# A change to a kernel

A Trainium2 kernel in raw Bass. Each change is traced through the code before it is run; then its result is given, and at the end why.

## The inputs

From the reference program:

~~~python
kernel_name = 'mk_flamingo_gated_d1_seqx_r4_825e32'
~~~

The reference program's inputs, by name, type and shape:

~~~text
x: float32 [4, 512, 512]
ctx_1024: float32 [4, 512, 256]
g_xattn: float32 [1]
g_ffn: float32 [1]
L0_xattn_Wq: float32 [128, 256]
L0_xattn_bq: float32 [128]
L0_xattn_Wk: float32 [128, 256]
L0_xattn_bk: float32 [128]
L0_ffn_W_up: float32 [2048, 512]
L0_ffn_W_gate: float32 [2048, 512]
L0_ffn_W_down: float32 [512, 2048]
~~~

## The kernel

This version passes the check below. Parts that the changes do not touch are left out, as marked.

~~~python
from contextlib import ExitStack
import concourse.bass as bass
from concourse import mybir
def gated_block_kernel(nc, x, xT, first, ctxT, wqkT, wugT, wdT, x1_dram, out):
    F32, F16, BF16 = mybir.dt.float32, mybir.dt.float16, mybir.dt.bfloat16
    ALU, ACT, AX = mybir.AluOpType, mybir.ActivationFunctionType, mybir.AxisListType
    P = 128
    NB, ROWS, DM = x.shape
    NC = ctxT.shape[2]
    KD = DM // P
    NT = ROWS // P
    NE = wdT.shape[1]
    WCOLS = NE * KD * P
    NABS = 4
    ACOLS = WCOLS // NABS
    NU = NE // 2
    NN = 2 * NU
    UC = 2 * KD * P
    LN_EPS, Q_EPS = 1e-5, 1e-8
    NWARM = 6
    FW = first.shape[2]
    XS = 2.0 ** 8
    HS = 2.0 ** -5
    MAGIC = 1.5 * 2.0 ** 23
# ... lines 25 to 27 left out
    with stack:
        def sb(name, shape, dt=F32):
            return stack.enter_context(nc.sbuf_tensor(name, shape, dt))
        def sem(name):
            return stack.enter_context(nc.semaphore(name))
# ... lines 33 to 46 left out
        NG = NB * NT
        small = sb("small", [P, 200])
        used = [0]
        def cut(n):
            used[0] += n
            return small[:, used[0] - n:used[0]]
# ... lines 53 to 72 left out
        pair = [stack.enter_context(nc.psum_tensor(f"pair{j}", [P, 1024], F32)) for j in range(4)]
        bank = [pair[j // 2][:, (j % 2) * 512:(j % 2 + 1) * 512] for j in range(8)]
# ... lines 75 to 105 left out
        s_c = {c: sem(f"s_c{c}") for c in ("11", "12", "22")}
        s_silu = {c: sem(f"s_silu{c}") for c in ("11", "12", "21", "22")}
        s_mul = {c: sem(f"s_mul{c}") for c in ("11", "12", "21", "22")}
        s_hi = {c: sem(f"s_hi{c}") for c in ("11", "12", "21", "22")}
        s_lo = {c: sem(f"s_lo{c}") for c in ("11", "12", "21", "22")}
        SUMS = ("S1", "S2", "S3", "S4")
        s_sh = {c: sem(f"s_sh{c}") for c in SUMS}
        s_shi = {c: sem(f"s_shi{c}") for c in SUMS}
        s_slo = {c: sem(f"s_slo{c}") for c in SUMS}
        s_tw, s_fin, s_ef = sem("s_tw"), sem("s_fin"), sem("s_ef")
        s_half = sem("s_half")
        s_dt, s_ev, s_shift = sem("s_dt"), sem("s_ev"), sem("s_shift")
        A11, A12, A21, A22, S1, S2, S4, S3 = range(8)
        T_ORDER = ("B11", "B21", "T3", "T1", "T2", "B22", "T4")
        T_ORDER_B = ("T3", "B11", "B21", "T1", "T2", "B22", "T4")
        PIECES = ("T3",)
        P_OF = {"B11": 1, "B21": 2, "T1": 5, "T2": 6, "B22": 3, "T3": 7, "T4": 4}
        T_BLK = {"B11": 0, "B21": 1, "B22": 2, "T1": 3, "T2": 4, "T3": 5, "T4": 6}
        HSLOT = {"11": 0, "12": 1, "21": 2, "22": 3}
        LAST_D = NN - 4
        FIN = ([(j, t) for j, first in ((1, 0), (1, 2), (6, 0), (5, 0), (7, 0), (2, 0), (3, 0), (4, 0)) for t in (first, first + 1)] +
               [(j, t) for j in (5, 2, 6, 3, 7, 4) for t in (2, 3)])
        OPERAND = {1: "11", 2: "21", 3: "S4", 4: "22", 5: "S1", 6: "S2", 7: "S3"}
        WEIGHT = {1: (0, 0), 2: (1, 0), 3: (1, 1), 4: "T4", 5: "T1", 6: "T2", 7: "T3"}
        TARGET = {1: (0, 0), 2: (0, 0), 3: (0, 1), 4: (1, 0), 5: (1, 1), 6: (0, 1), 7: (1, 1)}
        def t_done(n, blk):
            return T_ORDER.index(blk) + 1 if n < NU else 7 + T_ORDER_B.index(blk) + 1
        def x_tile(b, i):
            return x_sb[:, (b * NT + i) * DM:(b * NT + i + 1) * DM]
        def y_tile(b, i):
            return x_tile(b % 2, i)
        def rows(ap):
            return ap.rearrange("p (h n) -> p h n", h=2)
        def xn_tile(b, i):
            return xf[:, b * NT * DM:(b + 1) * NT * DM].rearrange("p (h n) -> p h n", h=2)[:, :, i * 256:(i + 1) * 256]
        def xf_half(b, h):
            return in_tiles(xf[:, (2 * b + h) * 1024:(2 * b + h + 1) * 1024])
        def in_tiles(block):
            return block.rearrange("p (i n) -> p i n", i=NT)
        def xb_block(lo, blk):
            return (xb_hi, xb_lo)[lo][:, T_BLK[blk] * 1024:(T_BLK[blk] + 1) * 1024]
        def d_tb_done(n, blk):
            return 32 if n < NU else 32 + 2 * NT * 16 if blk in PIECES else 64
        def f16_half(block, h):
            return in_tiles(block.bitcast(F16)[:, h * 1024:(h + 1) * 1024])
# ... lines 151 to 166 left out
        def at_batch(b):
            return at_sb[b % 2].rearrange("p (k m) -> p k m", k=KD)
        def pt_bank(b, i):
            return (ps_pt[0], ps_pt[1], ps_e[0], ps_e[1])[i] if b == 0 else ps_pt[i % 2]
        def e_bank(b, i):
            return (ps_x if b == 0 and i >= 2 else ps_e)[i % 2]
        def p_rows(b, i):
            if b == 0 and i >= 2:
                return at_sb[1][:, (i % 2) * DM:(i % 2 + 1) * DM]
            return p_sb[i % 2]
        def xt_tile(i):
            return xt_flat[:, i * KD * P:(i + 1) * KD * P].rearrange("p (k t) -> p k t", k=KD)
        def w_unit(m, u):
            return w_sb[:, m * WCOLS + u * UC:m * WCOLS + (u + 1) * UC]
        def a_unit(m, u):
            return wbf[:, m, u * 2 * UC:u * 2 * UC + UC]
        def a_blk(u, a):
            return wbf[:, :, u * 2 * UC + a * 256:u * 2 * UC + (a + 1) * 256]
        def h_part(n, c, lo):
            o = (HSLOT[c] + 4 * lo) * 512
            return h_ring[n % 4][:, o:o + 512]
        def sum_f32(c):
            return xf[:, 4096 + SUMS.index(c) * 512:4096 + (SUMS.index(c) + 1) * 512]
        def sum_part(n, c, lo):
            if c == "S1":
                return h_part(n, "12", lo)
            k = ((n - LAST_D) * 3 + SUMS.index(c) - 1) * 2 + lo
            for home, size in ((xt_flat, 8), (xf[:, 6144:8192], 8), (t3_flat, 4), (early, 4)):
                if k < size:
                    return home[:, k * 256:(k + 1) * 256].bitcast(F16)
                k -= size
        def hidden(n, c, lo):
            return h_part(n, c, lo) if c in HSLOT else sum_part(n, c, lo)
        def hidden_ready(n, c):
            return (s_lo[c], n + 1) if c in HSLOT else (s_slo[c], n - LAST_D + 1)
        def last_td(r, c):
            view = t_d[:, 8 * DM:16 * DM].rearrange("p (u r c n) -> p u r c n", u=4, r=2, c=2)
            return view[:, :, r, c, :]
        def last_t(blk):
            m, u = {"T1": (0, 0), "T2": (0, 4), "T3": (1, 0), "T4": (1, 4)}[blk]
            units = wbf[:, m, :].rearrange("p (u c) -> p u c", u=NU)
            return units[:, u:u + 4, A21 * 256:(A21 + 1) * 256]
        def fin_done(j, t):
            return FIN.index((j, t)) + 1
        def fin_bank(j, t):
            return bank[{1: (0, 1, 6, 7), 6: (0, 1, 6, 7), 7: (0, 1, 6, 7), 4: (0, 1, 6, 7),
                         5: (2, 3, 2, 3), 3: (2, 3, 2, 3), 2: (4, 5, 4, 5)}[j][t]][:, 0:256]
        def fin_rows(j, t):
            b, c = TARGET[j]
            return y_tile(b, t)[:, c * 256:(c + 1) * 256]
        def cb(n, c):
            return cbuf[c][n % len(cbuf[c])]
        def d_half_done(n, c):
            return n - 4 - n % 2 + (1 if c in ("12", "22") else 0) + 1
        def hold(eng, s, value):
            eng.wait_ge(s, value)
            eng.nop(nofuse=True)
        block = stack.enter_context(nc.Block())
        @block.sync
        def _(sp):
            def load_ctx(b):
                if b > 1:
                    sp.wait_ge(s_proj, 2 * (b - 1))
                sp.dma_start(ctx_sb, ctxT[b].rearrange("p c r -> p (c r)")).then_inc(d_ctx[b], 16)
            def load_x(b):
                sp.dma_start(x_sb[:, b * NT * DM:(b + 1) * NT * DM].rearrange("p (i n) -> p i n", i=NT),
                             x[b].rearrange("(i p) n -> p i n", p=P)).then_inc(d_x[b], 16)
            def load_xt(b, i):
                if b > 0:
                    sp.wait_ge(s_xm, (b - 1) * NT + i + 1)
                sp.dma_start(xt_tile(i), xT[b, i]).then_inc(d_xt[i], 16)
            def load_ug(m, c):
                sp.dma_start(w_sb[:, m * WCOLS + c * ACOLS:m * WCOLS + (c + 1) * ACOLS],
                             wugT[m][:, c * ACOLS:(c + 1) * ACOLS]).then_inc(d_w[m][c], 16)
            def down_cols(c):
                return wdT.rearrange("p e n -> p (e n)")[:, c * ACOLS:(c + 1) * ACOLS]
            def load_down(c):
                if c >= 2:
                    sp.wait_ge(s_abs, 2 * NABS + c)
                sp.dma_start(xf[:, (2 if c == 0 else 3) * ACOLS:(3 if c == 0 else 4) * ACOLS],
                             down_cols(c)).then_inc(d_w[2][c], 16)
            for c in range(NC):
                sp.dma_start(first_sb[:, c, :], first[:, c, :]).then_inc(d_first[c], 16)
            load_ctx(1)
            sp.dma_start(wqk[:, :, :, :], wqkT).then_inc(d_qk, 16)
# ... lines 252 to 272 left out
            def spill(g):
                sp.wait_ge(s_x1, g + 1)
                sp.dma_start(x1_dram[g // NT - 2, g % NT], x_tile(g // NT, g % NT)).then_inc(d_spill, 16)
            def stage_down(c):
                if c == 0:
                    sp.wait_ge(s_xm, NG)
                elif c == 1:
                    sp.wait_ge(s_td, 4)
                else:
                    sp.wait_ge(s_tda, c - 1)
                sp.dma_start(xt_flat[:, :], down_cols(c)).then_inc(d_dw, 16)
# ... lines 284 to 324 left out
            for blk in ("B11", "B21", "T1", "T2", "B22", "T3", "T4"):
                transpose_block(NU, blk)
            def store(b, i):
                sp.wait_ge(s_ev, 24 + b * NT + i + 1)
                return sp.dma_start(out[b, i * P:(i + 1) * P, :], y_tile(b, i))
            for b in range(2):
                for i in range(NT):
                    store(b, i).then_inc(d_half[b], 16)
                sp.wait_ge(d_half[b], 16 * NT)
                sp.wait_ge(d_spill, 16 * 8)
                sp.dma_start(x_sb[:, b * NT * DM:(b + 1) * NT * DM].rearrange("p (i n) -> p i n", i=NT),
                             x1_dram[b].rearrange("i p n -> p i n")).then_inc(d_re[b], 16)
            for b, t, j in ((2, 0, 3), (2, 1, 3), (3, 0, 4), (3, 1, 4), (2, 2, 3), (2, 3, 3), (3, 2, 4)):
                sp.wait_ge(s_ef, fin_done(j, t))
                sp.dma_start(out[b, t * P:(t + 1) * P, :], y_tile(b, t)).then_inc(d_out, 16)
            for c in (1, 0):
                sp.wait_ge(s_ef, fin_done((4, 7)[c], 3))
                sp.dma_start(out[3, 3 * P:4 * P, c * 256:(c + 1) * 256], y_tile(3, 3)[:, c * 256:(c + 1) * 256])\
                    .then_inc(d_out, 16)
            sp.wait_ge(d_out, 16 * 9)
        @block.gpsimd
        def _(pool):
            pool.memset(ones[:, :], 1.0).then_inc(s_ones, 1)
            pool.memset(ident[:, :], 0.0).then_inc(s_id, 1)
            pool.memset(mhalf, -0.5).then_inc(s_const, 1)
# ... lines 350 to 357 left out
            def step(ins):
                steps[0] += 1
                ins.then_inc(s_pool, 1)
                hold(pool, s_pool, steps[0])
            def coef(ins):
                coefs[0] += 1
                ins.then_inc(s_cf, 1)
                pool.wait_ge(s_cf, coefs[0])
            def rstd1(b, i):
                g = b * NT + i
                hold(pool, s_ln1, g + 1)
                step(pool.tensor_scalar(ve1[:, i:i + 1], mv1[:, i, 1:2], LN_EPS, 1.0, ALU.add, ALU.mult))
                step(pool.tensor_tensor(r1[:, i:i + 1], ve1[:, i:i + 1], mhalf, ALU.pow))
                step(pool.tensor_tensor(tr1[:, i:i + 1], r1[:, i:i + 1], tanh_sb[:, 0:1], ALU.mult))
                pool.tensor_scalar(km1[:, g:g + 1], mv1[:, i, 0:1], tr1[:, i:i + 1], -1.0, ALU.mult, ALU.mult)\
                    .then_inc(s_r1, 1)
            def rstd2(b, i):
                hold(pool, s_ln2, b * NT + i + 1)
                step(pool.tensor_scalar(ve2[:, i:i + 1], mv2[:, i, 1:2], LN_EPS, 1.0 / XS ** 2, ALU.add, ALU.mult))
                pool.tensor_tensor(r2[:, i:i + 1], ve2[:, i:i + 1], mhalf, ALU.pow).then_inc(s_r2, 1)
            def sum_1(u):
                hold(pool, s_tern, u + 1)
                if u == 2:
                    hold(pool, s_half, 1)
                pool.tensor_tensor(a_blk(u, S1), a_blk(u, A21), a_blk(u, A22), ALU.add).then_inc(s_sum, 1)
            def sum_2(u):
                hold(pool, s_sum, 4 * u + 1)
                pool.tensor_tensor(a_blk(u, S2), a_blk(u, S1), a_blk(u, A11), ALU.subtract).then_inc(s_sum, 1)
            def sum_4(u):
                hold(pool, s_sum, 4 * u + 2)
                pool.tensor_tensor(a_blk(u, S4), a_blk(u, A12), a_blk(u, S2), ALU.subtract).then_inc(s_sum, 1)
            def sum_3(u):
                pool.tensor_tensor(a_blk(u, S3), a_blk(u, A11), a_blk(u, A21), ALU.subtract).then_inc(s_sum, 1)
            pool.wait_ge(s_tanh, 1)
            pool.wait_ge(s_const, 4)
            rstd1(0, 0)
            rstd1(0, 1)
            for b in range(NB - 1):
                for i in range(NT):
# ... lines 397 to 401 left out
                    if b == 2 and i == 0:
                        pool.wait_ge(s_red, 2)
                        coef(pool.tensor_scalar(kap0[:, :], scale[:, 0:1], XS / HS, 0.0, ALU.mult, ALU.add))
                        coef(pool.tensor_tensor(kap[:, :], kap0[:, :], mone[:, :], ALU.pow))
                        pool.tensor_scalar(su[:, :], scale[:, 0:1], 1.0 / XS, 0.0, ALU.mult, ALU.add).then_inc(s_coef, 1)
            rstd1(NB - 1, 2)
            sum_1(0)
# ... lines 409 to 429 left out
            hold(pool, s_tl, t_done(NU, "T1"))
            pool.tensor_tensor(xf_half(3, 0), xf_half(3, 1), xf_half(3, 0), ALU.subtract).then_inc(s_t2, 1)
            hold(pool, s_t2, 2)
            pool.tensor_tensor(xf_half(2, 1), xf_half(2, 1), xf_half(3, 0), ALU.subtract).then_inc(s_t4, 1)
            hold(pool, s_tda, 3)
            hold(pool, d_tb["T3"], d_tb_done(NU, "T3"))
            hold(pool, s_sum, 4 * NU)
            pool.tensor_tensor(last_t("T1"), last_td(0, 1), last_td(0, 0), ALU.subtract).then_inc(s_tw, 1)
            pool.tensor_tensor(last_t("T3"), last_td(1, 1), last_td(0, 1), ALU.subtract).then_inc(s_tw, 1)
            hold(pool, s_tw, 1)
            pool.tensor_tensor(last_t("T2"), last_td(1, 1), last_t("T1"), ALU.subtract).then_inc(s_tw, 1)
            hold(pool, s_tw, 3)
            pool.tensor_tensor(last_t("T4"), last_td(1, 0), last_t("T2"), ALU.subtract).then_inc(s_tw, 1)
            def h_of(n, c):
                return cb(n, c)[:, 0:512]
            def low_s(n, c):
                hold(pool, s_shi[c], n - LAST_D + 1)
                pool.tensor_tensor(sum_part(n, c, 1), sum_f32(c), sum_part(n, c, 0), ALU.subtract).then_inc(s_slo[c], 1)
            for k in range(4):
                n = LAST_D + k
                hold(pool, s_mul["12"], n + 1)
                if k > 0:
                    hold(pool, s_slo["S3"], k)
                pool.tensor_tensor(sum_f32("S3"), h_of(n, "11"), h_of(n, "12"), ALU.subtract).then_inc(s_sh["S3"], 1)
                hold(pool, s_mul["22"], n + 1)
                if k > 0:
                    hold(pool, s_slo["S1"], k)
                pool.tensor_tensor(sum_f32("S1"), h_of(n, "12"), h_of(n, "22"), ALU.add).then_inc(s_sh["S1"], 1)
                hold(pool, s_sh["S3"], k + 1)
                if k > 0:
                    hold(pool, s_slo["S2"], k)
                pool.tensor_tensor(sum_f32("S2"), h_of(n, "22"), sum_f32("S3"), ALU.subtract).then_inc(s_sh["S2"], 1)
                low_s(n, "S3")
                hold(pool, s_mul["21"], n + 1)
                hold(pool, s_sh["S2"], k + 1)
                if k > 0:
                    hold(pool, s_slo["S4"], k)
                pool.tensor_tensor(sum_f32("S4"), h_of(n, "21"), sum_f32("S2"), ALU.subtract).then_inc(s_sh["S4"], 1)
                low_s(n, "S4")
        @block.tensor
        def _(pe):
            def project(b, m):
                if m == 0:
                    pe.wait_ge(d_ctx[b], 16)
                for c in range(NC):
                    last = pe.matmul((ps_q, ps_k)[m], wqk[:, c, m, :], ctx_sb[:, c * ROWS:(c + 1) * ROWS],
                                     start=(c == 0), stop=(c == NC - 1))
                last.then_inc(s_proj, 1)
            def energy(b, i):
                if b == 0 and i == 0:
                    pe.wait_ge(s_k0, 2)
                    pe.wait_ge(s_q0, 1)
                elif b == 0 and i == 2:
                    pe.wait_ge(s_qk, 2)
                elif i == 0:
                    pe.wait_ge(s_qk, b * 2 + 2)
                if i >= 2 and b > 0:
                    pe.wait_ge(s_exp, b * NT + i - 1)
                pe.matmul(e_bank(b, i), q_sb[:, i * P:(i + 1) * P], k_sb, start=True, stop=True).then_inc(s_e, 1)
            def transpose_p(b, i):
                if b == 0 and i > 0:
                    pe.wait_ge(s_pn0, i)
                else:
                    pe.wait_ge(s_pn, max(b - 1, 0) * NT + i + 1 + (b > 0))
                if b > 0:
                    pe.wait_ge(s_at, b * NT + i - (i > 0))
                for k in range(KD):
                    cols = slice(k * P, (k + 1) * P)
                    last = pe.transpose(pt_bank(b, i)[:, cols], p_rows(b, i)[:, cols], ident[:, :])
                last.then_inc(s_pt, 1)
            def mix(b, i):
# ... lines 501 to 512 left out
                last.then_inc(s_xm, 1)
            def total(lo, hi, count, at):
                pe.wait_ge(s_abs, count)
                pe.matmul(at[:, 0:hi - lo], ones[:, :], wabs[:, lo:hi], start=True, stop=True).then_inc(s_tot, 1)
            pe.wait_ge(s_ones, 1)
            for _ in range(NWARM):
# ... lines 519 to 580 left out
            def product1(n):
# ... lines 582 to 592 left out
                if n >= 4:
                    pe.wait_ge(s_ev, 4 * min(n - 3, LAST_D))
                product(n, 1, ps_c[n % 2], A11, "B11", True)
            def product2(n):
                if n == 0:
                    pe.wait_ge(s_exp, NG)
                else:
                    pe.wait_ge(s_c["11"], n)
                product(n, 2, ps_y, A12, "B21", True)
            def product5(n):
                if n == 0:
                    pe.wait_ge(s_x1, NG)
                else:
                    pe.wait_ge(s_c["12"], n)
                if n < NU:
                    pe.wait_ge(s_sum, 4 * n + 1)
                product(n, 5, ps_z, S1, "T1", True)
            def product6(n):
                pe.wait_ge(s_cp1, n + 1)
                if n < NU:
                    pe.wait_ge(s_sum, 4 * n + 2)
                product(n, 6, ps_c[n % 2], S2, "T2", False)
            def product3(n):
                pe.wait_ge(s_cp5, n + 1)
                if n < NU:
                    pe.wait_ge(s_sum, 4 * n + 3)
                product(n, 3, ps_z, S4, "B22", False)
            def product7(n):
                pe.wait_ge(s_cu2, n + 1)
                if n < NU:
                    pe.wait_ge(s_sum, 4 * n + 4)
                product(n, 7, ps_c[n % 2], S3, "T3", False)
            def product4(n):
                pe.wait_ge(s_c["22"], n + 1)
                product(n, 4, ps_c[n % 2], A22, "T4", False)
            def expand(dst, units, b, i, first, last, lo_col=0, hi_col=DM):
                for n in units:
                    for r in range(2):
# ... lines 631 to 643 left out
            def down_half(n):
                q, h = (n - 3) // 2, (n - 3) % 2
                for i in range(NT):
                    if i < 2:
                        pe.wait_ge(s_mul["21"], n)
                    else:
                        pe.wait_ge(s_ev, 4 * (n - 3) + i - 1)
                    expand(ps_c[(n - 1) % 2][:, (i % 2) * 512:(i % 2 + 1) * 512], (2 * q, 2 * q + 1), h, i, True, True)
# ... lines 652 to 655 left out
                product6(n)
                product3(n)
                if n >= 3:
                    down_half(n)
                product7(n)
                product1(n + 1)
                product2(n + 1)
                product5(n + 1)
                product4(n)
            n = NN - 1
            ends = (NN - 4, NN - 3, NN - 2)
            def final(j, t, units, first, last):
                for u in units:
                    c = OPERAND[j]
                    ready, count = hidden_ready(u, c)
                    pe.wait_ge(ready, count)
                    w = WEIGHT[j]
                    cols = last_t(w)[:, u - LAST_D, :] if j >= 4 else last_td(*w)[:, u - LAST_D, :]
                    for lo in range(2):
                        ins = pe.matmul(fin_bank(j, t), hidden(u, c, lo)[:, t * P:(t + 1) * P], cols,
                                        start=first and u == units[0] and lo == 0,
                                        stop=last and u == units[-1] and lo == 1, skip_group_check=j in (3, 4, 6, 7))
                if last:
                    ins.then_inc(s_fin, 1)
            product6(n)
            product3(n)
            product7(n)
            pe.wait_ge(s_mul["21"], n)
            pe.wait_ge(s_ev, 4 * LAST_D)
            for t in range(2):
                final(1, t, ends + (n,), True, True)
            product4(n)
            pe.wait_ge(s_tw, 4)
            pe.wait_ge(s_c["11"], NN)
            for t in range(2):
                final(5, t, ends, True, False)
            for t in range(2):
                pe.wait_ge(s_ef, fin_done(1, t))
                final(6, t, ends, False, False)
            pe.wait_ge(s_c["12"], NN)
            for t in range(2):
                final(2, t, ends, True, False)
            pe.wait_ge(s_mul["21"], NN)
            for t in range(2, 4):
                final(1, t, ends + (n,), True, True)
            for t in range(2):
                final(6, t, (n,), False, True)
            for t in range(2):
                final(5, t, (n,), False, True)
            for t in range(2):
                pe.wait_ge(s_ef, fin_done(6, t))
                final(7, t, ends + (n,), False, True)
            for t in range(2):
                final(2, t, (n,), False, True)
            for t in range(2):
                pe.wait_ge(s_ef, fin_done(5, t))
                final(3, t, ends + (n,), False, True)
            for t in range(2):
                pe.wait_ge(s_ef, fin_done(7, t))
                final(4, t, ends + (n,), False, True)
            for t in range(2, 4):
                pe.wait_ge(s_ef, fin_done(3, t - 2))
                final(5, t, ends + (n,), True, True)
            for t in range(2, 4):
                pe.wait_ge(s_ef, fin_done(2, t - 2))
                final(2, t, ends + (n,), True, True)
            for t in range(2, 4):
                pe.wait_ge(s_ef, fin_done(1, t))
                final(6, t, ends + (n,), False, True)
            for t in range(2, 4):
                pe.wait_ge(s_ef, fin_done(5, t))
                final(3, t, ends + (n,), False, True)
            for t in range(2, 4):
                pe.wait_ge(s_ef, fin_done(6, t))
                final(7, t, ends + (n,), False, True)
            for t in range(2, 4):
                pe.wait_ge(s_ef, fin_done(7, t))
                final(4, t, ends + (n,), False, True)
        @block.scalar
        def _(act):
            def sum_abs(m, c):
                act.wait_ge(d_w[m][c], 16)
                if m < 2:
                    src = w_sb[:, m * WCOLS + c * ACOLS:m * WCOLS + (c + 1) * ACOLS]
                else:
                    src = xf[:, (2 if c == 0 else 3) * ACOLS:(3 if c == 0 else 4) * ACOLS]
                k = m * NABS + c
                if 2 <= k < 2 * NABS:
                    act.wait_ge(s_abs, k - 1)
                junk = src if m == 2 else (xb_hi, xb_lo)[k % 2][:, 5 * 1024:7 * 1024]
                act.activation(junk, src, ACT.Abs,
                               accum_out=wabs[:, m * NABS + c:m * NABS + c + 1]).then_inc(s_abs, 1)
            def bias_qk(b, m):
                if m == 0 and b > 0:
                    act.wait_ge(s_e, b * NT)
                act.wait_ge(s_proj, (b - 1) * 2 + m + 1)
                act.activation((q_sb, k_sb)[m], (ps_q, ps_k)[m], ACT.Identity,
                               bias=bqk_sb[:, m:m + 1]).then_inc(s_qk, 1)
            def exp_row(b, i):
                if b > 0:
                    act.wait_ge(s_pt, b * NT + i - 1)
                act.wait_ge(s_max, b * NT + i + 1)
                act.activation(p_rows(b, i), e_bank(b, i), ACT.Exp, bias=nmax[:, i:i + 1],
                               accum_out=zsum[:, i:i + 1]).then_inc(s_exp, 1)
            def norm_p(b, i):
                act.wait_ge(s_rz, b * NT + i + 1)
                act.activation(p_rows(b, i), p_rows(b, i), ACT.Copy, scale=rz[:, i:i + 1]).then_inc(s_pn, 1)
            def copy_at(b, i):
                act.wait_ge(s_pt, b * NT + i + 1)
                act.activation(at_batch(b)[:, :, i * P:(i + 1) * P],
                               pt_bank(b, i).rearrange("p (k m) -> p k m", k=KD), ACT.Copy).then_inc(s_at, 1)
            def round_unit(u):
                act.wait_ge(s_inv, 1)
                for m in range(2):
                    act.activation(w_unit(m, u), w_unit(m, u), ACT.Identity, bias=magic,
                                   scale=inv[:, m:m + 1]).then_inc(s_round, 1)
            def sign_unit(u):
                act.wait_ge(s_round, 2 * u + 2)
                act.activation(wbf[:, :, u * 2 * UC:u * 2 * UC + UC],
                               w_sb[:, :].rearrange("p (m c) -> p m c", m=2)[:, :, u * UC:(u + 1) * UC],
                               ACT.Sign, bias=nmagic).then_inc(s_tern, 1)
            def sign_part(u, m):
                act.wait_ge(s_round, 2 * u + m + 1)
                ins = act.activation(a_unit(m, u), w_unit(m, u), ACT.Sign, bias=nmagic)
                if m == 1:
                    ins.then_inc(s_tern, 1)
                else:
                    ins.then_inc(s_half, 1)
            def high_t(n, blk, src):
                before = ({"B22": "B11", "T3": "B21", "T2": "T3"} if n < NU else
                          {"B22": "B11", "T2": "B11", "T4": "B21"}).get(blk)
                if before:
                    act.wait_ge(d_tb[before], d_tb_done(n, before))
                act.activation(stage(n, blk, 0), src, ACT.Copy).then_inc(s_th, 1)
# ... lines 790 to 880 left out
            def silu(n, c):
                if c == "21":
                    act.wait_ge(s_p[4], n + 1)
                    if n > 0:
                        act.wait_ge(s_lo["21"], n)
                    if n > LAST_D:
                        act.wait_ge(s_sh["S4"], n - LAST_D)
                    src = ps_c[n % 2][:, 0:512]
                else:
                    act.wait_ge(s_c[c], n + 1)
                    src = cb(n, c)[:, 0:512]
                if n == 0:
                    act.wait_ge(s_coef, 1)
                act.activation(cb(n, c)[:, 0:512], src, ACT.Silu, scale=su[:, :]).then_inc(s_silu[c], 1)
            def high_h(n, c):
                act.wait_ge(s_mul[c], n + 1)
                if n >= 4:
                    act.wait_ge(s_dt, 4 * d_half_done(n, c))
                act.activation(h_part(n, c, 0), cb(n, c)[:, 0:512], ACT.Copy).then_inc(s_hi[c], 1)
            def high_s(n, c):
                act.wait_ge(s_sh[c], n - LAST_D + 1)
                if c == "S1":
                    act.wait_ge(s_dt, 4 * d_half_done(n, "12"))
                act.activation(sum_part(n, c, 0), sum_f32(c), ACT.Copy).then_inc(s_shi[c], 1)
            def copy_1(n):
                act.wait_ge(s_p[1], n + 1)
                if n == 0:
                    act.wait_ge(s_tl, t_done(0, "T2"))
                else:
                    act.wait_ge(s_lo["11"], n)
                if n > LAST_D:
                    act.wait_ge(s_sh["S3"], n - LAST_D)
                act.activation(cb(n, "11"), ps_c[n % 2][:, :], ACT.Copy).then_inc(s_cp1, 1)
            def copy_u2(n):
                act.wait_ge(s_p[6], n + 1)
                if n == 0:
                    act.wait_ge(s_tl, t_done(0, "T4"))
                else:
                    act.wait_ge(s_lo["12"], min(n, LAST_D))
                if n > LAST_D:
                    act.wait_ge(s_sh["S1"], n - LAST_D)
                act.activation(cb(n, "12"), ps_c[n % 2][:, :], ACT.Copy).then_inc(s_cu2, 1)
            def copy_5(n):
                act.wait_ge(s_p[5], n + 1)
                if n == 0:
                    act.wait_ge(s_tl, t_done(0, "T1"))
                elif n == 1:
                    act.wait_ge(s_tl, t_done(0, "B22"))
                else:
                    act.wait_ge(s_lo["22"], n - 1)
                if n > LAST_D + 1:
                    act.wait_ge(s_sh["S2"], n - LAST_D - 1)
                act.activation(cb(n, "22"), ps_z[:, :], ACT.Copy).then_inc(s_cp5, 1)
            def shift(b, i):
                act.wait_ge(s_ev, 4 * {0: 2, 1: 5, 2: 8, 3: 9}[b] + i + 1)
                act.activation(y_tile(b, i), y_tile(b, i), ACT.Identity, bias=km1[:, b * NT + i:b * NT + i + 1])\
                    .then_inc(s_shift, 1)
            def round_down(c):
                act.wait_ge(d_dw, 16 * (c + 1))
                act.wait_ge(s_inv, 2)
                act.activation(xt_flat[:, :], xt_flat[:, :], ACT.Identity, bias=magic, scale=inv[:, 2:3])\
                    .then_inc(s_dround, 1)
            def sign_down(c):
                act.wait_ge(s_dround, c)
                act.wait_ge(d_spill, 16 * 8)
                act.wait_ge(s_x2n, NG if c > 1 else 3 * NT)
                act.activation(t_d[:, c * ACOLS:(c + 1) * ACOLS], xt_flat[:, :], ACT.Sign, bias=nmagic).then_inc(s_tda, 1)
# ... lines 948 to 951 left out
            high_t(0, "T4", xf_half(0, 1))
            sign_part(2, 1)
            copy_5(0)
            copy_u2(0)
            silu(0, "11")
            for n in range(NN):
                down = n >= 3
                if n > 0:
                    silu(n - 1, "21")
                    copy_u2(n)
                if n == 7:
                    shift(0, 0)
                if n > LAST_D:
                    high_s(n - 1, "S1")
                    high_s(n - 1, "S2")
                if n > 0:
                    high_h(n - 1, "21")
                high_h(n, "11")
                if n == 7:
                    shift(0, 1)
                silu(n, "12")
                if n == 0:
                    round_unit(3)
                if n == 1:
                    sign_unit(3)
                if n == 3:
                    round_unit(4)
                    sign_unit(4)
                if n == 4:
                    round_unit(5)
# ... lines 982 to 1040 left out
        def _(dve):
            def row_max(b, i):
                dve.wait_ge(s_e, b * NT + i + 1)
                dve.tensor_reduce(nmax[:, i:i + 1], e_bank(b, i), AX.X, ALU.max, negate=True).then_inc(s_max, 1)
            def row_rsum(b, i):
                hold(dve, s_exp, b * NT + i + 1)
                dve.reciprocal(rz[:, i:i + 1], zsum[:, i:i + 1]).then_inc(s_rz, 1)
            marks = [0]
            def stats1(b, i):
                if i == 0:
                    hold(dve, d_x[b], 16)
                dve.bn_stats(st1[:, i, :], x_tile(b, i)).then_inc(s_bs, 1)
                marks[0] += 1
                return marks[0]
            def aggregate1(b, i, mark):
                hold(dve, s_bs, mark)
                dve.bn_aggr(mv1[:, i, :], st1[:, i, :]).then_inc(s_ln1, 1)
            def make_x1(b, i):
                hold(dve, s_r1, b * NT + i + 1)
                dve.wait_ge(s_xm, b * NT + i + 1)
                dve.scalar_tensor_tensor(x_tile(b, i), ps_x[i % 2], tr1[:, i:i + 1], x_tile(b, i),
                                         ALU.mult, ALU.add).then_inc(s_x1, 1)
            def stats2(b, i):
                hold(dve, s_x1, b * NT + i + 1)
                dve.bn_stats(st2[:, i, :], x_tile(b, i)).then_inc(s_bs, 1)
                marks[0] += 1
                return marks[0]
            def aggregate2(b, i, mark):
                hold(dve, s_bs, mark)
                dve.bn_aggr(mv2[:, i, :], st2[:, i, :]).then_inc(s_ln2, 1)
            def norm_x1(b, i):
                g = b * NT + i
                if b >= 2:
                    dve.wait_ge(s_abs, 2 * NABS + (1 if b == 2 else 4))
                hold(dve, s_r2, g + 1)
                dve.tensor_scalar(xn_tile(b, i), rows(x_tile(b, i)), mv2[:, i, 0:1], r2[:, i:i + 1],
                                  ALU.subtract, ALU.mult).then_inc(s_x2n, 1)
            def weight_scale(lo, hi, at, before):
                dve.wait_ge(s_tot, 1 if lo == 0 else 2)
                dve.tensor_reduce(wred[:, lo:hi], at[:, 0:(hi - lo) * NABS].rearrange("p (m c) -> p m c", m=hi - lo),
                                  AX.X, ALU.add).then_inc(s_red, 1)
                hold(dve, s_red, before + 1)
                dve.tensor_scalar(scale[:, lo:hi], wred[:, lo:hi], 1.0 / (P * WCOLS), Q_EPS, ALU.mult, ALU.add)\
                    .then_inc(s_red, 1)
                hold(dve, s_red, before + 2)
                dve.reciprocal(inv[:, lo:hi], scale[:, lo:hi]).then_inc(s_inv, 1)
                dve.tensor_scalar(thr[:, lo:hi], scale[:, lo:hi], 0.5, None, ALU.mult).then_inc(s_red, 1)
                dve.tensor_scalar(nthr[:, lo:hi], scale[:, lo:hi], -0.5, None, ALU.mult).then_inc(s_thr, 1)
            def low_t(n, blk, src):
                hold(dve, s_th, t_done(n, blk))
                dve.tensor_tensor(stage(n, blk, 1), src, stage(n, blk, 0), ALU.subtract).then_inc(s_tl, 1)
# ... lines 1092 to 1102 left out
            for b in range(NB):
                last = b == NB - 1
                for i in range(NT):
# ... lines 1106 to 1132 left out
                    if b == 2:
# ... lines 1134 to 1141 left out
                        if i == 3:
                            hold(dve, s_t1, 1)
                            hold(dve, s_tl, t_done(0, "B11"))
                            dve.tensor_tensor(xf_half(0, 0), t3_sb, xf_half(0, 0), ALU.add).then_inc(s_t2, 1)
                    if last:
                        if i == 0:
# ... lines 1148 to 1157 left out
            def add_11(n):
                dve.wait_ge(s_p[2], n + 1)
                hold(dve, s_cp1, n + 1)
                dve.tensor_tensor(cb(n, "11"), ps_y[:, :], cb(n, "11"), ALU.add).then_inc(s_c["11"], 1)
            def add_12(n):
                dve.wait_ge(s_p[3], n + 1)
                hold(dve, s_cu2, n + 1)
                dve.tensor_tensor(cb(n, "12"), ps_z[:, :], cb(n, "12"), ALU.add).then_inc(s_c["12"], 1)
            def add_22(n):
                dve.wait_ge(s_p[7], n + 1)
                hold(dve, s_cp5, n + 1)
                dve.tensor_tensor(cb(n, "22"), ps_c[n % 2][:, :], cb(n, "22"), ALU.add).then_inc(s_c["22"], 1)
            def make_h(n, c):
                hold(dve, s_silu[c], n + 1)
                gate = ps_c[n % 2][:, 512:1024] if c == "21" else cb(n, c)[:, 512:1024]
                dve.scalar_tensor_tensor(cb(n, c)[:, 0:512], cb(n, c)[:, 0:512], kap[:, :], gate,
                                         ALU.mult, ALU.mult).then_inc(s_mul[c], 1)
            def low_h(n, c):
                hold(dve, s_hi[c], n + 1)
                dve.tensor_tensor(h_part(n, c, 1), cb(n, c)[:, 0:512], h_part(n, c, 0), ALU.subtract)\
                    .then_inc(s_lo[c], 1)
            def low_s(n, c):
                hold(dve, s_shi[c], n - LAST_D + 1)
                dve.tensor_tensor(sum_part(n, c, 1), sum_f32(c), sum_part(n, c, 0), ALU.subtract).then_inc(s_slo[c], 1)
            def ternary_down(e):
                if e == 0:
                    hold(dve, d_spill, 16 * 8)
                    hold(dve, s_thr, 2)
                    hold(dve, s_red, 6)
                    hold(dve, d_dw, 16)
                else:
                    hold(dve, s_td, e)
                part, tmp = xt_flat[:, e * DM:(e + 1) * DM], t_tmp
                dve.tensor_scalar(tmp, part, nthr[:, 2:3], None, ALU.is_lt).then_inc(s_beld, 1)
                hold(dve, s_beld, e + 1)
                dve.scalar_tensor_tensor(t_d[:, e * DM:(e + 1) * DM], part, thr[:, 2:3], tmp,
                                         ALU.is_gt, ALU.subtract).then_inc(s_td, 1)
            def evict(k, at, b, i):
                dve.wait_ge(s_dt, k + 1)
                if k == 0:
                    hold(dve, s_coef, 2)
                if 32 <= k < 40 and i == 0:
                    hold(dve, d_re[b % 2], 16)
                if 16 <= k < 20:
                    hold(dve, s_shift, k - 16 + 1)
                if 28 <= k < 32:
                    hold(dve, s_shift, k - 24 + 1)
                if 40 <= k < 48:
                    hold(dve, s_shift, k - 40 + 9)
                dve.scalar_tensor_tensor(y_tile(b, i), at, c_out[:, :], y_tile(b, i), ALU.mult, ALU.add)\
                    .then_inc(s_ev, 1)
            def evict_half(n, i):
                q, h = (n - 3) // 2, (n - 3) % 2
                evict(4 * (n - 3) + i, ps_c[(n - 1) % 2][:, (i % 2) * 512:(i % 2 + 1) * 512], h if q < 4 else 2 + h, i)
            def final_evict(j, t):
                dve.wait_ge(s_fin, fin_done(j, t))
                held = {2: 1, 3: 6, 7: 5}.get(j)
                if held:
                    hold(dve, s_ef, fin_done(held, t))
                dve.scalar_tensor_tensor(fin_rows(j, t), fin_bank(j, t), c_out[:, :], fin_rows(j, t),
                                         ALU.mult, ALU.add).then_inc(s_ef, 1)
            add_11(0)
            weight_scale(2, 3, ps_pt[0], 3)
            for n in range(NN - 1):
                down = 3 <= n
                if n > 0:
                    make_h(n - 1, "21")
                if n == 3:
# ... lines 1226 to 1236 left out
                if down:
# ... lines 1238 to 1243 left out
                    if n == 5:
                        hold(dve, s_t3, 2)
                        dve.tensor_tensor(xf_half(3, 0), xf_half(3, 0), xf_half(2, 0), ALU.subtract).then_inc(s_t1, 1)
                    if n == 6:
                        low_t(NU, "B21", xf_half(2, 1))
# ... lines 1249 to 1271 left out
                if n == 4:
                    norm_x1(NB - 1, 2)
                    norm_x1(NB - 1, 3)
                    hold(dve, s_x2n, NG)
                    dve.wait_ge(d_tb["T4"], d_tb_done(0, "T4"))
                    dve.tensor_tensor(t3_sb, xf_half(3, 1), xf_half(3, 0), ALU.subtract).then_inc(s_t3, 1)
                if n == 5:
                    hold(dve, s_t1, 2)
                    low_t(NU, "B11", xf_half(2, 0))
                if n in (0, 1):
                    ternary_down(n)
                if n == 2:
                    ternary_down(2)
            n = NN - 1
            make_h(n - 1, "21")
            make_h(n, "11")
            add_12(n)
            low_h(n, "11")
            add_22(n)
            make_h(n, "12")
            low_s(n - 1, "S1")
            low_s(n - 1, "S2")
            final_evict(1, 0)
            make_h(n, "22")
            final_evict(1, 1)
            low_h(n - 1, "21")
            low_h(n, "22")
            make_h(n, "21")
            low_s(NN - 1, "S1")
            low_s(NN - 1, "S2")
            low_h(NN - 1, "21")
            for j, t in FIN[2:]:
                final_evict(j, t)
def kernel(x, ctx_1024, g_xattn, g_ffn, L0_xattn_Wq, L0_xattn_bq, L0_xattn_Wk, L0_xattn_bk,
           L0_ffn_W_up, L0_ffn_W_gate, L0_ffn_W_down):
    import numpy as np
    import concourse.bacc as bacc
    from concourse.bass_utils import run_bass_kernel_spmd
    P = 128
    f = np.ascontiguousarray
    x, ctx = np.asarray(x), np.asarray(ctx_1024)
    NB, T, D = x.shape
    C = ctx.shape[2]
    E = L0_ffn_W_up.shape[0]
    def in_chunks(w):
        return np.asarray(w).reshape(E // P, P, D // P, P).transpose(3, 0, 2, 1).reshape(P, -1)
    wqk = np.stack([np.asarray(L0_xattn_Wq).T, np.asarray(L0_xattn_Wk).T], 1)
    extra = np.stack([np.asarray(L0_xattn_bq), np.asarray(L0_xattn_bk),
                      np.broadcast_to(np.asarray(g_xattn)[0], P), np.broadcast_to(np.asarray(g_ffn)[0], P)], 1)
    arrays = {
        "x": f(x),
        "xT": f(x.reshape(NB, T // P, P, D // P, P).transpose(0, 1, 4, 3, 2)),
        "first": f(np.concatenate([wqk.reshape(C // P, P, 2, P)[:, :, ::-1].reshape(C // P, P, 2 * P),
                                   ctx[0].T.reshape(C // P, P, T),
                                   np.broadcast_to(extra, (C // P, P, 4))], 2).transpose(1, 0, 2)),
        "ctxT": f(ctx.reshape(NB, T, C // P, P).transpose(0, 3, 2, 1)),
        "wqkT": f(wqk.reshape(C // P, P, 2, P).transpose(1, 0, 2, 3)),
        "wugT": f(np.stack([in_chunks(L0_ffn_W_up), in_chunks(L0_ffn_W_gate)])),
        "wdT": f(np.asarray(L0_ffn_W_down).T.reshape(E // P, P, D).transpose(1, 0, 2)),
    }
    nc = bacc.Bacc("TRN2", target_bir_lowering=False, num_devices=1)
    aps = [nc.dram_tensor(f"in_{n}", a.shape, mybir.dt.from_np(a.dtype), kind="ExternalInput").ap()
           for n, a in arrays.items()]
    x1_dram = nc.dram_tensor("x1_dram", (2, T // P, P, D), mybir.dt.float32, kind="Internal").ap()
    out = nc.dram_tensor("out", (NB, T, D), mybir.dt.float32, kind="ExternalOutput").ap()
    gated_block_kernel(nc, *aps, x1_dram, out)
    r = run_bass_kernel_spmd(nc, [{f"in_{n}": a for n, a in arrays.items()}], core_ids=[0])
    return r.results[0]["out"]
~~~

## The check

Each version is built for the chip and then run in the instruction-level simulator with its race detector on. The run must end, and the outputs must be finite and agree with the reference within bounds. A version can fail by a data race, a semaphore race, a deadlock, NaN or inf, wrong values, a read of memory that it has not written, or a refusal by the build. The simulator fills memory that was never written with NaN and refuses most reads of bytes that still belong to an earlier tile.

## Change 1, to the kernel above

~~~diff
--- before.py
+++ after.py
@@ -123,8 +123,7 @@
         T_BLK = {"B11": 0, "B21": 1, "B22": 2, "T1": 3, "T2": 4, "T3": 5, "T4": 6}
         HSLOT = {"11": 0, "12": 1, "21": 2, "22": 3}
         LAST_D = NN - 4
-        FIN = ([(j, t) for j, first in ((1, 0), (1, 2), (6, 0), (5, 0), (7, 0), (2, 0), (3, 0), (4, 0)) for t in (first, first + 1)] +
-               [(j, t) for j in (5, 2, 6, 3, 7, 4) for t in (2, 3)])
+        FIN = [(j, t) for j in (1, 6, 5, 7, 2, 3, 4) for t in range(NT)]
         OPERAND = {1: "11", 2: "21", 3: "S4", 4: "22", 5: "S1", 6: "S2", 7: "S3"}
         WEIGHT = {1: (0, 0), 2: (1, 0), 3: (1, 1), 4: "T4", 5: "T1", 6: "T2", 7: "T3"}
         TARGET = {1: (0, 0), 2: (0, 0), 3: (0, 1), 4: (1, 0), 5: (1, 1), 6: (0, 1), 7: (1, 1)}
@@ -209,8 +208,9 @@
         def fin_done(j, t):
             return FIN.index((j, t)) + 1
         def fin_bank(j, t):
-            return bank[{1: (0, 1, 6, 7), 6: (0, 1, 6, 7), 7: (0, 1, 6, 7), 4: (0, 1, 6, 7),
-                         5: (2, 3, 2, 3), 3: (2, 3, 2, 3), 2: (4, 5, 4, 5)}[j][t]][:, 0:256]
+            if j in (1, 6, 7, 4):
+                return bank[t][:, 0:256]
+            return bank[(4 if j in (5, 3) else 6) + t // 2][:, (t % 2) * 256:(t % 2 + 1) * 256]
         def fin_rows(j, t):
             b, c = TARGET[j]
             return y_tile(b, t)[:, c * 256:(c + 1) * 256]
@@ -334,7 +334,7 @@
                 sp.wait_ge(d_spill, 16 * 8)
                 sp.dma_start(x_sb[:, b * NT * DM:(b + 1) * NT * DM].rearrange("p (i n) -> p i n", i=NT),
                              x1_dram[b].rearrange("i p n -> p i n")).then_inc(d_re[b], 16)
-            for b, t, j in ((2, 0, 3), (2, 1, 3), (3, 0, 4), (3, 1, 4), (2, 2, 3), (2, 3, 3), (3, 2, 4)):
+            for b, t, j in ((2, 0, 3), (2, 1, 3), (2, 2, 3), (2, 3, 3), (3, 0, 4), (3, 1, 4), (3, 2, 4)):
                 sp.wait_ge(s_ef, fin_done(j, t))
                 sp.dma_start(out[b, t * P:(t + 1) * P, :], y_tile(b, t)).then_inc(d_out, 16)
             for c in (1, 0):
@@ -445,7 +445,7 @@
             def low_s(n, c):
                 hold(pool, s_shi[c], n - LAST_D + 1)
                 pool.tensor_tensor(sum_part(n, c, 1), sum_f32(c), sum_part(n, c, 0), ALU.subtract).then_inc(s_slo[c], 1)
-            for k in range(4):
+            for k in range(3):
                 n = LAST_D + k
                 hold(pool, s_mul["12"], n + 1)
                 if k > 0:
@@ -665,16 +665,17 @@
             n = NN - 1
             ends = (NN - 4, NN - 3, NN - 2)
             def final(j, t, units, first, last):
+                c, w = OPERAND[j], WEIGHT[j]
+                if t == 0:
+                    ready, count = hidden_ready(units[-1], c)
+                    pe.wait_ge(ready, count)
                 for u in units:
-                    c = OPERAND[j]
-                    ready, count = hidden_ready(u, c)
-                    pe.wait_ge(ready, count)
-                    w = WEIGHT[j]
-                    cols = last_t(w)[:, u - LAST_D, :] if j >= 4 else last_td(*w)[:, u - LAST_D, :]
+                    cols = last_t(w)[:, u - LAST_D, :] if j >= 4 else last_td(*w)[:, u - LAST_D, :] if j < 3 else \
+                        last_td(1, 1)[:, u - LAST_D, :]
                     for lo in range(2):
                         ins = pe.matmul(fin_bank(j, t), hidden(u, c, lo)[:, t * P:(t + 1) * P], cols,
                                         start=first and u == units[0] and lo == 0,
-                                        stop=last and u == units[-1] and lo == 1, skip_group_check=j in (3, 4, 6, 7))
+                                        stop=last and u == units[-1] and lo == 1, skip_group_check=True)
                 if last:
                     ins.then_inc(s_fin, 1)
             product6(n)
@@ -682,53 +683,33 @@
             product7(n)
             pe.wait_ge(s_mul["21"], n)
             pe.wait_ge(s_ev, 4 * LAST_D)
-            for t in range(2):
+            pe.wait_ge(s_c["11"], NN)
+            for t in range(NT):
                 final(1, t, ends + (n,), True, True)
             product4(n)
             pe.wait_ge(s_tw, 4)
-            pe.wait_ge(s_c["11"], NN)
-            for t in range(2):
+            pe.wait_ge(s_c["12"], NN)
+            for t in range(NT):
                 final(5, t, ends, True, False)
-            for t in range(2):
+            for t in range(NT):
                 pe.wait_ge(s_ef, fin_done(1, t))
                 final(6, t, ends, False, False)
-            pe.wait_ge(s_c["12"], NN)
-            for t in range(2):
+            pe.wait_ge(s_mul["21"], NN)
+            for t in range(NT):
                 final(2, t, ends, True, False)
-            pe.wait_ge(s_mul["21"], NN)
-            for t in range(2, 4):
-                final(1, t, ends + (n,), True, True)
-            for t in range(2):
+            for t in range(NT):
                 final(6, t, (n,), False, True)
-            for t in range(2):
+            for t in range(NT):
                 final(5, t, (n,), False, True)
-            for t in range(2):
+            for t in range(NT):
                 pe.wait_ge(s_ef, fin_done(6, t))
                 final(7, t, ends + (n,), False, True)
-            for t in range(2):
+            for t in range(NT):
                 final(2, t, (n,), False, True)
-            for t in range(2):
+            for t in range(NT):
                 pe.wait_ge(s_ef, fin_done(5, t))
                 final(3, t, ends + (n,), False, True)
-            for t in range(2):
-                pe.wait_ge(s_ef, fin_done(7, t))
-                final(4, t, ends + (n,), False, True)
-            for t in range(2, 4):
-                pe.wait_ge(s_ef, fin_done(3, t - 2))
-                final(5, t, ends + (n,), True, True)
-            for t in range(2, 4):
-                pe.wait_ge(s_ef, fin_done(2, t - 2))
-                final(2, t, ends + (n,), True, True)
-            for t in range(2, 4):
-                pe.wait_ge(s_ef, fin_done(1, t))
-                final(6, t, ends + (n,), False, True)
-            for t in range(2, 4):
-                pe.wait_ge(s_ef, fin_done(5, t))
-                final(3, t, ends + (n,), False, True)
-            for t in range(2, 4):
-                pe.wait_ge(s_ef, fin_done(6, t))
-                final(7, t, ends + (n,), False, True)
-            for t in range(2, 4):
+            for t in range(NT):
                 pe.wait_ge(s_ef, fin_done(7, t))
                 final(4, t, ends + (n,), False, True)
         @block.scalar
@@ -961,12 +942,15 @@
                     copy_u2(n)
                 if n == 7:
                     shift(0, 0)
+                if n == NN - 1:
+                    high_h(n, "11")
                 if n > LAST_D:
                     high_s(n - 1, "S1")
                     high_s(n - 1, "S2")
                 if n > 0:
                     high_h(n - 1, "21")
-                high_h(n, "11")
+                if n < NN - 1:
+                    high_h(n, "11")
                 if n == 7:
                     shift(0, 1)
                 silu(n, "12")
@@ -1283,6 +1267,11 @@
                 if n == 2:
                     ternary_down(2)
             n = NN - 1
+            def last_sum(c, a, b, op):
+                hold(dve, s_slo[c], 3)
+                dve.tensor_tensor(sum_f32(c), a, b, op).then_inc(s_sh[c], 1)
+            def h_of(c):
+                return cb(n, c)[:, 0:512]
             make_h(n - 1, "21")
             make_h(n, "11")
             add_12(n)
@@ -1290,17 +1279,32 @@
             add_22(n)
             make_h(n, "12")
             low_s(n - 1, "S1")
+            make_h(n, "22")
+            hold(dve, s_mul["12"], NN)
+            last_sum("S3", h_of("11"), h_of("12"), ALU.subtract)
+            final_evict(1, 0)
+            final_evict(1, 1)
             low_s(n - 1, "S2")
-            final_evict(1, 0)
-            make_h(n, "22")
-            final_evict(1, 1)
+            final_evict(1, 2)
+            hold(dve, s_mul["22"], NN)
+            last_sum("S1", h_of("12"), h_of("22"), ALU.add)
+            final_evict(1, 3)
+            make_h(n, "21")
             low_h(n - 1, "21")
+            hold(dve, s_sh["S3"], 4)
+            last_sum("S2", h_of("22"), sum_f32("S3"), ALU.subtract)
+            low_s(n, "S1")
+            low_s(n, "S2")
+            hold(dve, s_mul["21"], NN)
+            hold(dve, s_sh["S2"], 4)
+            last_sum("S4", h_of("21"), sum_f32("S2"), ALU.subtract)
+            low_s(n, "S3")
+            low_h(n, "21")
+            for t in range(NT):
+                final_evict(6, t)
+            low_s(n, "S4")
             low_h(n, "22")
-            make_h(n, "21")
-            low_s(NN - 1, "S1")
-            low_s(NN - 1, "S2")
-            low_h(NN - 1, "21")
-            for j, t in FIN[2:]:
+            for j, t in FIN[2 * NT:]:
                 final_evict(j, t)
 def kernel(x, ctx_1024, g_xattn, g_ffn, L0_xattn_Wq, L0_xattn_bq, L0_xattn_Wk, L0_xattn_bk,
            L0_ffn_W_up, L0_ffn_W_gate, L0_ffn_W_down):
~~~

### Trace

**Step 1. The hunks in order.**
- `FIN`: order becomes j = 1,6,5,7,2,3,4, each with t = 0..3. It sets the counts on `s_ef` and `s_fin`.
- `fin_bank`: j in 1,6,7,4 use banks 0..3. j in 5,3 use banks 4 and 5 in halves of 256 columns. j = 2 uses banks 6 and 7 in halves.
- Stores on sync: the order of the `s_ef` waits follows the new `FIN`.
- Pool: `for k in range(3)`; the sums of unit NN-1 leave Pool.
- `final`: one wait per call at t = 0, for the last unit. `skip_group_check=True` everywhere.
- PE tail: rows 0..3 go together, and six groups for rows 2 and 3 are removed with their `s_ef` waits.
- Scalar: `high_h(n, "11")` moves ahead of two `high_s` at n = NN-1.
- DVE tail: new `last_sum` and `h_of`; reordered `make_h`, `low_h`, `low_s` and `final_evict`.

**Step 2. Sizes.** `evict_half` covers n = 3..NN-2 with k = 4*(n-3)+i, and its last range is `40 <= k < 48`. So the last n is 14, NN = 16 and LAST_D = 12. The tail uses n = 15.

**Step 3. FIN against issue order.** DVE evicts (1,0..3), then (6,0..3), then `FIN[2 * NT:]`, which begins at (5,0). PE finishes 1, 6, 5, 7, 2, 3, 4. Do the indices agree? (6,0) is count 5, (5,0) is 9, (7,0) is 13, (2,0) is 17, (3,0) is 21 and (4,0) is 25, on both engines. The sync waits (2,t,3) are 21..24, then (3,t,4) from 25 on. They are monotone, with 28 in all. The order is consistent.

**Step 4. Do the early `final(1, t)` calls wait for something not yet available?** `pe.wait_ge(s_c["11"], NN)` needs `add_11(15)`. `make_h(15, "11")` already depends on it through `silu(15, "11")`, before any tail eviction. At t = 0 the wait is `s_lo["11"] >= 16`, from DVE `low_h(15, "11")`. That follows `make_h(14, "21")`, `make_h(15, "11")` and `add_12(15)`. `add_12` needs `s_p[3]`, and `product3(n)` is issued before the finals. `low_h` needs `high_h(15, "11")`, which now comes sooner on Scalar and waits on `s_mul["11"]` 16 and on `s_dt` 4*11 = 44. No cycle appears here.

**Step 5. Sums moved from Pool to DVE.** `last_sum("S3")` holds `s_slo["S3"]` 3, the third Pool `low_s`, whose chain contains Pool's third `s_sh["S3"]`. So DVE's fourth increment is ordered after Pool's three, and the slot `sum_f32("S3")` has been read. The S4 case is the same, by `hold(dve, s_slo[c], 3)`. For S1, DVE's own `low_s(14, "S1")` gives the third count. S2 gets its third from `low_s(14, "S2")`, issued before it. The operands `cb(15, "12")`, `cb(15, "22")` and `cb(15, "21")` have explicit holds on `s_mul`. The S3 operand `cb(15, "11")` was read by `low_h(15, "11")` after `s_hi["11"]` 16, which itself follows `s_mul["11"]` 16. These are SBUF operands on DVE and legal.

**Step 6. The DVE tail, line by line.**
- `make_h(14, "21")`, `make_h(15, "11")`, `add_12(15)`, `low_h(15, "11")`, `add_22(15)`: the last needs `s_p[7]` 16, from `product7(15)` issued before the finals.
- `make_h(15, "12")`: needs `silu(15, "12")`, after Scalar's `high_s(14, "S1")`, `high_s(14, "S2")` and `high_h(14, "21")`. Their counts come from Pool k = 2, from `s_dt` and from `make_h(14, "21")`.
- `low_s(14, "S1")`, `make_h(15, "22")`, S3, evictions (1,0) and (1,1), `low_s(14, "S2")`, eviction (1,2), S1, eviction (1,3): the evictions need only PE's finals of step 4.
- `make_h(15, "21")`, and directly after it `low_h(14, "21")`.

The last pair is reversed: the removed lines had `low_h(n - 1, "21")` first and `make_h(n, "21")` two places later.

**Step 7. Does the reversal matter?** `make_h(15, "21")` begins with `hold(dve, s_silu[c], n + 1)`, so it needs `s_silu["21"] >= 16`, the sixteenth `silu` of "21". That is `silu(15, "21")`, and its text is:

`if n > 0:` / `act.wait_ge(s_lo["21"], n)`

So Scalar waits for `s_lo["21"] >= 15`. The increment is in DVE's `low_h`: `.then_inc(s_lo[c], 1)`. Call m gives count m+1, so 15 comes from `low_h(14, "21")`, which stands behind the blocked `make_h(15, "21")` on the same DVE stream.

**Step 8. Could count 15 arrive from elsewhere?** Some lines of the DVE loop and the Scalar tail are left out. `low_h(14, "21")` must hold `s_hi["21"] >= 15`. That is Scalar's `high_h(14, "21")`, which waits for `s_mul["21"] >= 15`, given by `make_h(14, "21")`. This call is the first DVE instruction after the loop, so the hidden loop body, ending at n = 14, cannot have issued `low_h(14, "21")` usefully before it. An extra one there would itself block. In the tail the calls for "21" are `low_h(n - 1, "21")` and `low_h(n, "21")`, both behind `make_h(n, "21")`. The hidden Scalar tail can place `silu(15, "21")` anywhere; the wait is inside the function. A middle trip shows the rule working: at n = 7 `silu(7, "21")` needs count 7, from `low_h(6, "21")`, ahead of the `make_h(7, "21")` that opens trip 8.

So DVE waits for Scalar and Scalar waits for DVE, on every schedule. PE then stops at `pe.wait_ge(s_mul["21"], NN)`, and sync never sees its `s_ef` counts.

**Step 9. Remaining places: `fin_bank`.** `final(5, 0, ends, True, False)` writes bank 4 columns 0:256. `final(5, 1, ends, True, False)` then starts in columns 256:512 of the same bank. The Trainium skill (PSUM) states that `first_mm` clears the bits of the whole 2 KiB bank, so the later `final(5, 0, (n,), False, True)` would overwrite the partial sum of units 12..14. The same holds for j = 2 in banks 6 and 7. `skip_group_check=True` now covers these groups too. This would be wrong values, but the continuing groups come after the blocked point.

**Step 10. Bank sharing.** The eviction of (3,0) reads bank 4 while `final(3, 1)` may write its other half, with no wait between them. The PSUM page counts TensorE write against VectorE read on one bank and quadrant as a collision, disjoint columns included. This also needs evictions after `make_h(15, "21")`, which never run.

**Step 11. Is anything met before the hang?** Finals for j = 1 use four separate banks. The first part of j = 5 writes banks 4 and 5 after `s_c["12"]` 16. The j = 6 parts wait for `s_ef` of (1,t). No earlier fault appears in these lines.

**Step 12. Weighing.** The cycle of step 7 is certain and met first; the cleared written-bits and the shared banks lie behind it. The forecast is that the run stops with DVE at `make_h(15, "21")` and Scalar at `silu(15, "21")`.

Verdict before the run: it deadlocks (chance of passing: 2 in 100).

### Result

The version deadlocked.

~~~text
DeadlockException: Deadlock detected!
simulate(): machine quiescent with 5 timeline(s) still parked — deadlock:
  Core 0: ACT waits for DVE, DVE waits for ACT.
  Core 0: ACT is stuck at I-3947 (EventSemaphore, just before kernel.py:875): s_lo21 (Sem215) is 14 and must be >= 15. DVE I-5186 (TensorTensor, kernel.py:1161) would add 1, but comes 3 instructions after I-5182, where DVE is stuck; 1 more instruction would add to it.
  Core 0: DVE is stuck at I-5182 (EventSemaphore, just before kernel.py:1157): s_silu21 (Sem203) is 15 and must be >= 16. ACT I-3948 (Activation, kernel.py:875) would add 1, but comes 1 instruction after I-3947, where ACT is stuck.
  Core 0: PE is stuck at I-3001 (EventSemaphore, just before kernel.py:676): s_mul21 (Sem207) is 15 and must be >= 16. DVE I-5183 (TensorScalarPtr, kernel.py:1157) would add 1, but comes 1 instruction after I-5182, where DVE is stuck.
  Core 0: SP is stuck at I-225 (DMACopy, kernel.py:339): s_ef (Sem231) is 4 and must be >= 21. DVE I-5212 (TensorScalarPtr, kernel.py:1201) would add 1, but comes 19 instructions after I-5182, where DVE is stuck; 23 more instructions would add to it.
  Core 0: PL is stuck at I-5303 (EventSemaphore, just after kernel.py:447): barrier_Pool_Activation_PE_DVE_SP_gather (Sem96) is 0 and must be >= 4. ACT I-5294 (Drain, just after kernel.py:885) would add 1, but comes 9 instructions after I-3947, where ACT is stuck; 3 more instructions would add to it.
~~~

## Trying a fix

Steps 7 and 8 found the stop: ACT needs s_lo21 15, DVE needs s_silu21 16; the missing low_h lies 3 instructions after I-5182. Steps 9 and 10 found the faults behind it, so start bits and both directions of bank sharing are mended too.

~~~diff
--- before.py
+++ after.py
@@ -675,5 +675,5 @@
                     for lo in range(2):
                         ins = pe.matmul(fin_bank(j, t), hidden(u, c, lo)[:, t * P:(t + 1) * P], cols,
-                                        start=first and u == units[0] and lo == 0,
+                                        start=first and u == units[0] and lo == 0 and (j == 1 or t % 2 == 0),
                                         stop=last and u == units[-1] and lo == 1, skip_group_check=True)
                 if last:
@@ -708,5 +708,5 @@
                 final(2, t, (n,), False, True)
             for t in range(NT):
-                pe.wait_ge(s_ef, fin_done(5, t))
+                pe.wait_ge(s_ef, fin_done(5, t | 1))
                 final(3, t, ends + (n,), False, True)
             for t in range(NT):
@@ -1195,5 +1195,5 @@
                 evict(4 * (n - 3) + i, ps_c[(n - 1) % 2][:, (i % 2) * 512:(i % 2 + 1) * 512], h if q < 4 else 2 + h, i)
             def final_evict(j, t):
-                dve.wait_ge(s_fin, fin_done(j, t))
+                dve.wait_ge(s_fin, fin_done(j, t | 1 if j in (2, 3, 5) else t))
                 held = {2: 1, 3: 6, 7: 5}.get(j)
                 if held:
@@ -1290,6 +1290,6 @@
             last_sum("S1", h_of("12"), h_of("22"), ALU.add)
             final_evict(1, 3)
+            low_h(n - 1, "21")
             make_h(n, "21")
-            low_h(n - 1, "21")
             hold(dve, s_sh["S3"], 4)
             last_sum("S2", h_of("22"), sum_f32("S3"), ALU.subtract)
~~~

low_h(14, "21") now precedes the blocked make_h. Even t clears each shared bank once; odd t overwrites clear bits, then accumulates. The pair waits ask only for groups whose issue needs no later eviction, so they close no cycle. The left-out order of the Scalar tail and the left-out bank names remain the risk, likely matching the old tail. Chance of passing: 86 in 100.

The patched version passed the check.

The run confirms that the patched version ends with right values; it was not run on a chip. The cycle is cured, but the start condition and the two pair waits were tried only together with the swap, so no run proves any of them alone. The pair waits give up the overlap of a row's eviction with work on the other half of its bank. The forecast guessed at left-out Scalar lines and bank names.

## Why change 1 failed

Each engine's stream meets its waits in program order, so an increment queued behind a wait that depends on it never comes. The rule follows from the code. Before the change, `low_h(n - 1, "21")` stood ahead of `make_h(n, "21")` and supplied the count in time. A chip would hang too, since neither wait can be met; the Trainium skill's page on debugging hangs lists unsatisfiable semaphore waits as a cause (not run).

The trace in hindsight. The forecast was right, and step 7 decided it. Step 6 says "the removed lines had `low_h(n - 1, "21")` first"; that line is unchanged context, and `make_h(n, "21")` moved past it. Step 8's middle trip, placing `low_h(6, "21")` ahead of `make_h(7, "21")`, rests on left-out loop lines; the verdict does not.

Step 3 calls the sync waits monotone but leaves out the wait for `fin_done(7, 3)`, which is 16 and comes after the wait for 27; it is harmless, since the count is already met. Step 5 does not name Pool's read of `sum_f32("S2")` in its third S4 sum. What orders the DVE write after it is `silu(15, "21")`, which waits for `s_sh["S4"]` at 3 and feeds `make_h(15, "21")`.

No run reached the second faults of steps 9 and 10, so the results do not settle them. The patched version has neither: its `start=` condition lets only even t clear a bank for j = 5 and 2, and `t | 1` in both waits keeps PE and DVE off one bank together.

To carry over. When a change reorders calls on one engine, follow each moved wait to its producer on the other engine, and check whether that producer, directly or through further waits, needs an increment now queued behind the moved call.
